# A change to a kernel

A Trainium2 kernel in raw Bass. Each change is traced through the code before it is run; then its result is given, and at the end why.

## The inputs

From the reference program:

~~~python
kernel_name = 'mk_gnn_resnorm_d1_gnn_r32_e8a216'
_drawn_inputs = setup_inputs
def setup_inputs(seed: int=0):
    np.random.seed(seed)
    _w = jnp.asarray
    def _rec_inputs():
        import jax
        import jax.numpy as jnp
        _gk = jax.random.key(seed)
        x = -0.0005121 + 1.001 * jax.random.normal(jax.random.fold_in(_gk, 1), (3125, 64), jnp.float32)
        _s = jax.random.randint(jax.random.fold_in(_gk, 2), (25000,), 0, 3125, jnp.int32)
        _d = jax.random.randint(jax.random.fold_in(_gk, 3), (25000,), 0, 3125, jnp.int32)
        _loop = jnp.arange(3125, dtype=jnp.int32)
        src = jnp.concatenate([_s, _d, _loop])
        dst = jnp.concatenate([_d, _s, _loop])
        _o = jnp.argsort(dst, stable=True)
        src = src[_o]
        dst = dst[_o]
        edge_weight1 = jax.random.uniform(jax.random.fold_in(_gk, 12), (53125, 1), jnp.float32, 0.0, 0.999999)
        return (x, src, dst, edge_weight1)
    x, src, dst, edge_weight1 = _rec_inputs()
    def _L0_gnn_setup():
        import jax, jax.numpy as jnp
        import numpy as np
        N_NODES = 50000
        N_EDGES = 25000
        NODE_NF = 64
        HIDDEN_NF = 128
        def _linear_params(key, fan_in, fan_out):
            kw, kb = jax.random.split(key)
            bound = 1.0 / np.sqrt(fan_in)
            W = jax.random.uniform(kw, (fan_in, fan_out), minval=-bound, maxval=bound, dtype=jnp.float32)
            b = jax.random.uniform(kb, (fan_out,), minval=-bound, maxval=bound, dtype=jnp.float32)
            return (W, b)
        key = jax.random.key(seed)
        ks = jax.random.split(key, 8)
        h = jax.random.normal(ks[0], (N_NODES, NODE_NF), dtype=jnp.float32)
        row = jax.random.randint(ks[1], (N_EDGES,), 0, N_NODES)
        col = jax.random.randint(ks[2], (N_EDGES,), 0, N_NODES)
        dist = jax.random.uniform(ks[3], (N_EDGES, 1), dtype=jnp.float32)
        eW1, eb1 = _linear_params(ks[4], 2 * NODE_NF + 1, HIDDEN_NF)
        eW2, eb2 = _linear_params(ks[5], HIDDEN_NF, HIDDEN_NF)
        nW1, nb1 = _linear_params(ks[6], HIDDEN_NF + NODE_NF, HIDDEN_NF)
        nW2, nb2 = _linear_params(ks[7], HIDDEN_NF, NODE_NF)
        return {'h': h, 'row': row, 'col': col, 'dist': dist, 'eW1': eW1, 'eb1': eb1, 'eW2': eW2, 'eb2': eb2, 'nW1': nW1, 'nb1': nb1, 'nW2': nW2, 'nb2': nb2}
    _L0_gnn_all = _L0_gnn_setup()
    _L0_gnn_in = {k: v for k, v in _L0_gnn_all.items() if k in ('eW1', 'eb1', 'eW2', 'eb2', 'nW1', 'nb1', 'nW2', 'nb2')}
    del _L0_gnn_all
    return {'x': x, 'src': src, 'dst': dst, 'edge_weight1': edge_weight1, 'L0_gnn_eW1': _L0_gnn_in['eW1'], 'L0_gnn_eb1': _L0_gnn_in['eb1'], 'L0_gnn_eW2': _L0_gnn_in['eW2'], 'L0_gnn_eb2': _L0_gnn_in['eb2'], 'L0_gnn_nW1': _L0_gnn_in['nW1'], 'L0_gnn_nb1': _L0_gnn_in['nb1'], 'L0_gnn_nW2': _L0_gnn_in['nW2'], 'L0_gnn_nb2': _L0_gnn_in['nb2']}
def setup_inputs(seed=0):
    import zlib
    import numpy as np
    out = dict(_drawn_inputs(seed))
    spreads = {}
    factors = {'edge_weight1': 39.441, 'L0_gnn_nb1': 4.257}
    for name, (base, spread) in spreads.items():
        noise = np.random.default_rng([zlib.crc32(name.encode()), seed]).standard_normal(out[name].shape)
        drawn = base * np.exp(spread * noise) if base else spread * noise
        out[name] = jnp.asarray(drawn.astype(out[name].dtype))
    for name, factor in factors.items():
        out[name] = (out[name] * factor).astype(out[name].dtype)
    return out
~~~

## The kernel

This version passes the check below. Parts that the changes do not touch are left out, as marked.

~~~python
from contextlib import ExitStack
import concourse.bass as bass
from concourse import mybir
F32 = mybir.dt.float32
BF16 = mybir.dt.bfloat16
I32 = mybir.dt.int32
ALU = mybir.AluOpType
ACT = mybir.ActivationFunctionType
AX = mybir.AxisListType
ENG = mybir.EngineType
NODES, NF, HID = 3125, 64, 128
EDGES = 53125
LO = 125
WIN = NODES // LO
EP = 125
ECOL = EDGES // EP
SLOT = 128
GT = 4
SPLITS = 3
EPS = 1e-5
ROUND = 1.5 * 2.0 ** 23
LOAD = [50, 30, 40, 46, 52, 52, 52, 52, 51]
CHUNKS = len(LOAD)
COL0 = [sum(LOAD[:k]) for k in range(CHUNKS)]
EVEN = [n + n % 2 for n in LOAD]
LEFT = WIN * (SLOT - 1)
def full_tiles(k):
    n = (EP * LOAD[k] + (LEFT if k else 0)) // SLOT
    return n + 1 - n % 2
FULL = [full_tiles(k) for k in range(CHUNKS)]
COLS = [n + WIN for n in FULL]
SURE = [-(-(EP * sum(LOAD[:k + 1]) - LEFT) // SLOT) for k in range(CHUNKS)]
FLUSH = EDGES // SLOT
TILES = FLUSH + WIN
GROUPS = TILES // GT
TABLE = 512
CMAX, NMAX, BATCH = max(COLS), max(EVEN), 6
V = 4
HALF = WIN // 2 + 1
WSPLIT = [(0, HALF), (HALF, WIN)]
RING = 6
AHEAD = 6
HOTS32 = 5
SORTS = 3
ENC = 8192
TAG = 1 << 29
assert sum(LOAD) == ECOL and TILES % GT == 0 and all(n % 2 == 0 for n in LOAD[:-1]) and V * CMAX <= 512
assert all(EP * COL0[k] // SLOT + FULL[k] <= TABLE for k in range(CHUNKS)) and EP * max(LOAD) + SLOT <= 8000
def chunk_of(g):
    for k in range(CHUNKS):
        if GT * (g + 1) <= SURE[k]:
            return k
    return CHUNKS - 1
def laid(k):
    return COLS[k] if k == CHUNKS - 1 else FULL[k]
def batches(k):
    return [(a, min(BATCH, LOAD[k] - a)) for a in range(0, LOAD[k], BATCH)]
MATCH, SCAN, TOTAL, OFFSET, SUM, SLOTS, DEST, WINDOW, SORT, READ, CARRY, CLOSE, ENCODE, NODES_OF, NODE_X, RESIDUAL, LAY = (
    "match", "scan", "total", "offset", "sum", "slots", "dest", "window", "sort", "read", "carry", "close", "encode",
    "nodes_of", "node_x", "residual", "lay")
VECTOR, TENSOR = {}, {}
def at(table, step, *parts):
    table.setdefault(step, []).extend(parts)
def sorts(k, hots, steps):
    for i, (v, t) in enumerate(zip(hots, steps)):
        at(VECTOR, v, (SORT, k, i))
        at(TENSOR, t, (SORT, k, i))
    assert len(hots) == len(steps) == len(batches(k))
def plan():
# ... lines 70 to 81 left out
    at(VECTOR, 6, (WINDOW, 2, 0))
    sorts(2, [5, 6, 6, 7, 7, 8, 8], [6, 6, 7, 7, 8, 8, 8])
    at(TENSOR, 8, (CLOSE, 2, 0))
    at(VECTOR, 7, (NODES_OF, 3, 0))
    at(VECTOR, 9, (READ, 2, 0), (MATCH, 3, 0), (SCAN, 3, 0))
    at(VECTOR, 10, (SCAN, 3, 1), (TOTAL, 3, 0), (ENCODE, 3, 0))
    at(TENSOR, 10, (OFFSET, 3, 0))
    at(VECTOR, 11, (OFFSET, 3, 0), (SUM, 3, 0))
    at(TENSOR, 11, (DEST, 3, 0))
    at(VECTOR, 12, (DEST, 3, 0), (SUM, 3, 1))
    at(TENSOR, 12, (WINDOW, 3, 0))
    at(VECTOR, 13, (WINDOW, 3, 0), (SLOTS, 3, 0), (NODES_OF, 4, 0))
    at(TENSOR, 13, (CARRY, 3, 0))
    sorts(3, [13, 14, 14, 15, 16, 16, 17, 18], [14, 15, 15, 16, 17, 17, 18, 18])
    at(TENSOR, 18, (CLOSE, 3, 0))
    at(VECTOR, 16, (ENCODE, 4, 0))
    at(VECTOR, 19, (READ, 3, 0))
    for k in range(4, CHUNKS):
        r = SURE[k - 1] // GT - 4
        at(VECTOR, r - 17, (MATCH, k, 0))
# ... lines 102 to 112 left out
        sorts(k, range(r - 10, r - 1), range(r - 9, r))
        at(TENSOR, r - 1, (CLOSE, k, 0))
        at(VECTOR, r, (READ, k, 0))
    for n in range(6):
        at(TENSOR, 84 + 2 * n, (NODE_X, n, 0))
    for i in range(4):
        at(VECTOR, 85 + 2 * i, (RESIDUAL, 0, i))
# ... lines 120 to 124 left out
assert all((READ, k, 0) in sum((VECTOR.get(s, []) for s in range(SURE[k - 1] // GT - 3)), []) for k in range(1, CHUNKS))
CODED = {0: (0, COL0[1]), 1: (COL0[1], COL0[2]), 2: (COL0[2], COL0[3]), 3: (COL0[3], COL0[4]), 4: (COL0[4], ECOL)}
CODED_STEP = {5: 2, 11: 3, 17: 4}
BAT0 = [sum(len(batches(j)) for j in range(k)) for k in range(CHUNKS)]
FLUSH_GROUP = FLUSH // GT
TIGHT = FLUSH_GROUP - 4
SPANS = [(max(0, GT * n - FLUSH % GT), GT * n + GT - FLUSH % GT) for n in range(TILES // GT - FLUSH_GROUP)]
assert SPANS[-1][1] == WIN
PAIRS = [(b, min(b + 2, WIN)) for b in range(0, WIN, 2)]
PAIR_SPANS = [(a, min(a + 4, len(PAIRS))) for a in range(0, len(PAIRS), 4)]
PARTS = [(s, b, min(b + 4, WIN)) for s in range(1, SPLITS) for b in range(0, WIN, 4)]
USE_PQ = len(PAIR_SPANS)
USE_PARTS = USE_PQ + len(PAIRS)
USES = USE_PARTS + len(PARTS)
def part_use(s, b1):
    if s == 0:
        return USE_PQ + (b1 + 1) // 2 - 1
    return USE_PARTS + PARTS.index((s, (b1 - 1) // 4 * 4, b1))
OUT_SPANS = [(0, SPANS[1][1])] + SPANS[2:]
OUTS = len(OUT_SPANS)
LAST_SPLIT = [(0, 13), (13, 21), (21, WIN)]
ACT_SQUARES = (0, 1, 3)
ROWS = [(0, 112), (112, LO)]
def build(nc, x, src, dst, edge_weight, eW1, eb1, eW2, eb2, nW1, nb1, nW2, nb2, out):
    with ExitStack() as ctx:
        def sb(name, shape, dt=F32):
            return ctx.enter_context(nc.sbuf_tensor(name, shape, dt))
        def ps(name, shape, dt=F32):
            return ctx.enter_context(nc.psum_tensor(name, shape, dt))
        def sem(name):
            return ctx.enter_context(nc.semaphore(name))
        q_table = nc.dram_tensor("q_table", [NODES, HID], F32).ap()
        slot_table = nc.dram_tensor("slot_table", [1 + SPLITS, TABLE, SLOT], BF16).ap()
# ... lines 158 to 172 left out
        before = sb("before", [128, 128])
        ones = sb("ones", [128, 128])
# ... lines 175 to 182 left out
        n1a_sb = sb("n1a_sb", [HID, HID])
# ... lines 184 to 192 left out
        agg = [sb(f"agg{i}", [HID, NODES]) for i in range(2)]
# ... lines 194 to 203 left out
        in_win = sb("in_win", [EP, WIN * NMAX], BF16)
        count = sb("count", [EP, WIN * NMAX], BF16)
# ... lines 206 to 226 left out
        hT = load_hot_sb[:, 0:4 * GT * LO].rearrange("p (n l) -> p n l", n=4)
        hid_sb = load_hot_sb[:, 4 * GT * LO:6 * GT * LO].rearrange("p (n l) -> p n l", n=2)
# ... lines 229 to 243 left out
        hT_first = sb("hT_first", [HID, LO])
        n2_sum = sb("n2_sum", [HID, 1])
        yc = x_sb[:].rearrange("p (b f) -> p b f", b=WIN)
        square = sb("square", [LO, NF])
        squared = sb("squared", [LO, GT, NF])
        stat = sb("stat", [LO, 4, WIN])
        eps_sb = sb("eps_sb", [LO, 1])
        sort_ps = [ps(f"sort_ps{i}", [128, V, 128]) for i in range(2)]
        flat_ps = [t[:].rearrange("p v c -> p (v c)") for t in sort_ps]
        layT_ps = [t[0:CMAX, 0:256].bitcast(BF16).rearrange("p (v s) -> p v s", v=1 + SPLITS) for t in flat_ps]
        restT_ps = [t[0:V * WIN, 256:320].bitcast(BF16) for t in flat_ps]
        earlier_ps = [t[0:EP, 0:WIN] for t in flat_ps]
        all_ps = [t[0:EP, 32:32 + WIN] for t in flat_ps]
        dest_ps = [t[0:V * WIN, 64:65] for t in flat_ps]
        upto_ps = [t[0:WIN, 66:67] for t in flat_ps]
        window_ps = [t[0:1, 128:256] for t in flat_ps]
        pre_ps = [ps(f"pre_ps{i}", [128, 512]) for i in range(2)]
        e_ps = [ps(f"e_ps{i}", [128, 512]) for i in range(2)]
        seg_ps = [ps(f"seg_ps{i}", [128, 512]) for i in range(2)]
        y_banks = [e_ps[1], seg_ps[1], pre_ps[0], e_ps[0], seg_ps[1], pre_ps[0]]
        hid_banks = [flat_ps[0], flat_ps[1]] * 3 + [pre_ps[1]]
        work_ps = [pre_ps[0], pre_ps[1], e_ps[0], e_ps[1]]
        names = ("src_in src_rest_in dst_in w_landed x_in w1_in b2_in_sem w2_in nodes_in iotas_ready fills_ready zeros_ready "
                 "v_done ident_ready consts_ready agg_clear work_ready work_read wc_in "
                 "b2_ps_ready b2_copied q_stored enc_ready load_ready "
                 "totals_ready offsets_ready dest_ready dests_ready upto_ready window_ready window_read rest_ready restT_ps_ready restT_ready "
                 "to_ready hots_ready sort_mm sorted_ready index_ready sort_read w_split w_parted "
                 "hot_ready layT_ps_ready layT_ready hotT_ready hot32_ready step_ready pre_ready h1_ready e_ready e2_ready seg_ready "
                 "agg_added agg_whole hx_ps_ready hx_ready x_centred hid_ps_ready hid_summed hid_ready y_ready y_read ln_var ln_squares ln_sd ln_done out_stored").split()
        (src_in, src_rest_in, dst_in, w_landed, x_in, w1_in, b2_in_sem, w2_in, nodes_in, iotas_ready, fills_ready, zeros_ready,
         v_done, ident_ready, consts_ready, agg_clear, work_ready, work_read, wc_in,
         b2_ps_ready, b2_copied, q_stored, enc_ready, load_ready,
         totals_ready, offsets_ready, dest_ready, dests_ready, upto_ready, window_ready, window_read, rest_ready, restT_ps_ready, restT_ready,
         to_ready, hots_ready, sort_mm, sorted_ready, index_ready, sort_read, w_split, w_parted,
         hot_ready, layT_ps_ready, layT_ready, hotT_ready, hot32_ready, step_ready, pre_ready, h1_ready, e_ready, e2_ready, seg_ready,
         agg_added, agg_whole, hx_ps_ready, hx_ready, x_centred, hid_ps_ready, hid_summed, hid_ready, y_ready, y_read, ln_var, ln_squares, ln_sd, ln_done, out_stored) = (
            sem(n) for n in names)
        rows_in = [sem(f"rows_in{i}") for i in range(RING)]
        lay_stored = [sem(f"lay_stored{i}") for i in range(2)]
        slots_in = [sem(f"slots_in{i}") for i in range(AHEAD)]
        HOTS = 1 + V
        FILLS = 7
        def first_done(m):
            return (step_ready, m + 1) if m <= TIGHT else (pre_ready, m - TIGHT)
        def second_done(m):
            return (step_ready, m + 3) if m < TIGHT - 1 else (e_ready, m - TIGHT + 2)
        def seg_done(m):
            return (step_ready, m + 5) if m < TIGHT - 3 else (seg_ready, m - TIGHT + 4)
        def seg_bank(m):
            return seg_ps[m % 2 if m < TIGHT else 0]
        def table(t, t0, n, width):
            flat = t[:].rearrange("p t e -> p (t e)")
            at = slice(t0 * width, (t0 + n) * width) if isinstance(t0, int) else bass.ds(t0 * width, n * width)
            return flat[:, at].rearrange("p (t e) -> p t e", e=width)
        def windows_of(t, n):
            b0, b1 = SPANS[n]
            return t[:, 0:(b1 - b0) * LO].rearrange("p (b l) -> p b l", b=b1 - b0)
        block = ctx.enter_context(nc.Block())
        @block.sync
        def _(sp):
            def load_nodes(c0, c1, landed):
                for a, b in ROWS:
                    sp.dma_start(src_i[a:b, c0:c1], src.rearrange("(p t) -> p t", p=EP)[a:b, c0:c1]).then_inc(landed, 16)
            load_nodes(*CODED[0], src_in)
            for a, b in ROWS:
                sp.dma_start(w_in[a:b, :], edge_weight.rearrange("(p t) o -> p (t o)", p=EP)[a:b, :]).then_inc(w_landed, 16)
            for a, b in ROWS:
                sp.dma_start(dst_i[a:b, :], dst.rearrange("(p t) -> p t", p=EP)[a:b, :]).then_inc(dst_in, 16)
            load_nodes(COL0[1], ECOL, src_rest_in)
            sp.dma_start(eb1_sb[:], eb1.rearrange("(f a) -> f a", a=1)).then_inc(w2_in, 16)
            sp.dma_start(bw_in[:, 0, :], eb2.rearrange("(a f) -> a f", a=1)).then_inc(b2_in_sem, 16)
            sp.dma_start(bw_in[:, 1, :], eW1[2 * NF:2 * NF + 1, :]).then_inc(b2_in_sem, 16)
            sp.dma_start(w2_sb[:], eW2).then_inc(w2_in, 16)
            for e in range(2):
                sp.dma_start(n1x_sb[NF * e:NF * e + NF, e, :], nW1[0:NF, :]).then_inc(nodes_in, 16)
            sp.dma_start(n1a_sb[:], nW1[NF:NF + HID, :]).then_inc(nodes_in, 16)
            sp.dma_start(nb1_sb[:], nb1.rearrange("(f a) -> f a", a=1)).then_inc(nodes_in, 16)
            sp.dma_start(n2_sb[:], nW2).then_inc(nodes_in, 16)
            sp.dma_start(nb2_sb[:], nb2.rearrange("(a f) -> a f", a=1).to_broadcast([LO, NF])).then_inc(nodes_in, 16)
            q_rows_out = q_table.rearrange("(p b) f -> p b f", b=WIN)
            for n0, n1 in ((0, 7), (7, len(PAIRS))):
                sp.wait_ge(work_read, USE_PQ + n1)
                b0, b1 = PAIRS[n0][0], PAIRS[n1 - 1][1]
                for a, b in ROWS:
                    sp.dma_start(q_rows_out[a:b, b0:b1, :], q_sb[a:b, b0:b1, :]).then_inc(q_stored, 16)
            sp.wait_ge(b2_copied, SPLITS)
            sp.dma_start(p_table[LO:128].rearrange("p b s f -> p b (s f)"),
                         bw_part[:, 1].rearrange("p s f -> p (s f)").unsqueeze(1).to_broadcast([SPLITS, WIN, SPLITS * HID])) \
                .then_inc(wc_in, 16)
            by_tile = slot_table.rearrange("v t s -> t v s")
            def store_slots(k):
                n = FULL[k]
                sp.wait_ge(layT_ready, k + 1)
                t0 = nc.values_load_multi_w_load_instructions(
                    queue_i[0:1, k:k + 1], engines=(ENG.SP,), min_val=0, max_val=EP * COL0[k] // SLOT,
                    skip_runtime_bounds_check_because="no more full tiles than edges / 128")[1][0] if k else 0
                where = bass.ds(t0, n) if k else slice(0, n)
                sp.dma_start(by_tile[where], layT[0:n]).then_inc(lay_stored[k % 2], 16)
                sp.wait_ge(lay_stored[k % 2], 16 * (k // 2 + 1))
                if k == CHUNKS - 1:
                    sp.dma_start(by_tile[FLUSH:TILES], layT[n:n + WIN]).then_inc(lay_stored[1 - k % 2], 16)
                    sp.wait_ge(lay_stored[1 - k % 2], 16 * ((k - 1) // 2 + 2))
            for g in range(GROUPS):
                if g == 0 or chunk_of(g) != chunk_of(g - 1):
                    store_slots(chunk_of(g))
                if g >= AHEAD:
                    sp.wait_ge(*first_done(g - AHEAD))
                    sp.wait_ge(hotT_ready, g - AHEAD + 1)
                slots = slot_table[:, GT * g:GT * g + GT, :].rearrange("v t s -> v (t s)")
                sp.dma_start(lo_wide[:, g % AHEAD, :], slots[0:1].to_broadcast([128, GT * SLOT])).then_inc(slots_in[g % AHEAD], 16)
                sp.dma_start(hotT[LO:128, g % AHEAD, :], slots[1:1 + SPLITS]).then_inc(slots_in[g % AHEAD], 16)
            for i, (b0, b1) in enumerate(LAST_SPLIT):
                sp.wait_ge(ln_done, i + 1)
                for a, b in ROWS:
                    sp.dma_start(out.rearrange("(p b) f -> p b f", b=WIN)[a:b, b0:b1, :],
                                 yc[a:b, b0:b1, :]).then_inc(out_stored, 16)
            sp.wait_ge(out_stored, 32 * len(LAST_SPLIT))
        @block.scalar
        def _(act):
            A = nc.scalar
# ... lines 364 to 368 left out
            def clear(t):
                A.activation(t[:], ones[:, 0:1].to_broadcast([HID, NODES]), ACT.Copy, scale=0.0).then_inc(agg_clear, 1)
            act.wait_ge(fills_ready, 1)
            clear(agg[0])
            def twice(values):
                return values.unsqueeze(2).to_broadcast([EP, values.shape[1], 2])
            def high(t, a, b):
                return t[:, a:b].bitcast(BF16).rearrange("p (c e) -> p c e", e=2)[:, :, 1]
            def load_twice(v, a, b):
                t = w_in if v == 0 else enc_i[:, v - 1, :]
                A.activation(load[:, a:b, v, :], twice(high(t, a, b)), ACT.Copy).then_inc(load_ready, 1)
            def load_coded(k):
                act.wait_ge(enc_ready, k + 1)
                for v in range(1, V):
                    load_twice(v, *CODED[k])
            def split_weights(k):
                n, c = FULL[k], laid(k)
                bank = sort_ps[k % 2]
                act.wait_ge(sort_read, k + 1)
                if k:
                    act.wait_ge(layT_ps_ready, k)
                A.activation(lay[:, 1, 0:c], bank[:, 0, 0:c], ACT.Copy)
                if k < CHUNKS - 1:
                    A.activation(rest[:], bank[:, :, n:n + WIN], ACT.Copy).then_inc(rest_ready, 1)
                act.wait_ge(w_split, k + 1)
                A.activation(lay[:, 0, 0:c], lo_i[:, 0:c], ACT.Copy)
                A.activation(lay[:, 2:4, 0:c], w_rest[:, 1:3, 0:c], ACT.Copy).then_inc(w_parted, 1)
            def turn_lay(k):
                act.wait_ge(layT_ps_ready, k + 1)
                if k:
                    act.wait_ge(lay_stored[(k - 1) % 2], 16 * ((k - 1) // 2 + 1))
                A.activation(layT[0:laid(k)], layT_ps[k % 2][0:laid(k)], ACT.Copy).then_inc(layT_ready, 1)
            def turn_rest(k):
                act.wait_ge(restT_ps_ready, k)
                A.activation(restT[:], restT_ps[(k - 1) % 2], ACT.Copy).then_inc(restT_ready, 1)
# ... lines 404 to 420 left out
            def copy_part(i):
                s, b0, b1 = PARTS[i]
                act.wait_ge(work_ready, USE_PARTS + i + 1)
                A.activation(p_table[0:LO, b0:b1, s, :],
                             work_ps[(USE_PARTS + i) % 4][0:LO, 0:(b1 - b0) * HID].rearrange("p (b f) -> p b f", b=b1 - b0),
                             ACT.Copy).then_inc(work_read, 1)
# ... lines 427 to 444 left out
            def convert(g):
                act.wait_ge(hot_ready, g + 1)
                if g >= HOTS32:
                    act.wait_ge(*seg_done(g - HOTS32))
                A.activation(hot32[:, g % HOTS32], hot[:, g % 3, :, 0:LO], ACT.Copy).then_inc(hot32_ready, 1)
            def silu1(m):
                act.wait_ge(*first_done(m))
                if m >= 2:
                    act.wait_ge(*second_done(m - 2))
                A.activation(h1[:, m % 2, :], pre_ps[m % 2][:], ACT.Silu, bias=eb1_sb[:, 0:1]).then_inc(h1_ready, 1)
            def silu2(m):
                act.wait_ge(*second_done(m))
                if m >= 2:
                    act.wait_ge(*seg_done(m - 2))
                A.activation(e2[:, m % 2, :], e_ps[m % 2][:], ACT.Silu).then_inc(e2_ready, 1)
            def node_x(n):
                b0, b1 = SPANS[n]
                act.wait_ge(hx_ps_ready, n + 1)
                act.wait_ge(q_stored, 64)
                A.activation(hx[:, b0 * LO:b1 * LO], hid_banks[n][:, 0:(b1 - b0) * LO], ACT.Copy).then_inc(hx_ready, 1)
            def hidden(n):
                b0, b1 = SPANS[n]
                if n == 0:
                    act.wait_ge(nodes_in, 96)
                if n < 6:
                    act.wait_ge(hid_summed, n + 1)
                    before_silu = hid_sb[:, n % 2, :]
                else:
                    act.wait_ge(hid_ps_ready, n + 1)
                    before_silu = hid_banks[n]
                if n >= 5:
                    act.wait_ge(y_ready, n - 4)
                A.activation(hT[:, n % 4, 0:(b1 - b0) * LO] if n else hT_first[:], before_silu[:, 0:(b1 - b0) * LO], ACT.Silu,
                             bias=nb1_sb[:, 0:1]).then_inc(hid_ready, 1)
            def squares(i):
                act.wait_ge(y_read, i + 1)
                for b in range(*OUT_SPANS[i]):
                    summed = sum(OUT_SPANS[j][1] - OUT_SPANS[j][0] for j in ACT_SQUARES if j < i) + b - OUT_SPANS[i][0]
                    act.wait_ge(ln_var, summed)
                    A.activation(square[:], yc[:, b, :], ACT.Square, accum_out=stat[:, 1, b:b + 1]).then_inc(ln_var, 1)
            def deviation(i):
                b0, b1 = LAST_SPLIT[i]
                act.wait_ge(ln_var, sum(OUT_SPANS[j][1] - OUT_SPANS[j][0] for j in ACT_SQUARES if OUT_SPANS[j][1] <= b1))
                act.wait_ge(ln_squares, sum(1 for j in range(OUTS) if j not in ACT_SQUARES and OUT_SPANS[j][1] <= b1))
                A.activation(stat[:, 2, b0:b1], stat[:, 1, b0:b1], ACT.Sqrt, bias=eps_sb[:, 0:1],
                             scale=1.0 / NF).then_inc(ln_sd, 1)
            for m in range(GROUPS):
                if m > TIGHT:
# ... lines 493 to 520 left out
            hidden(4)
            squares(0)
            hidden(5)
            squares(1)
            hidden(6)
            act.wait_ge(fills_ready, FILLS)
            deviation(0)
            squares(3)
            deviation(1)
            deviation(2)
        @block.gpsimd
        def _(pool):
            P = nc.gpsimd
            P.iota(part_i[:], pattern=[[0, 1]], base=0, channel_multiplier=1).then_inc(iotas_ready, 1)
            P.iota(iota_i[:], pattern=[[1, 512]], base=0, channel_multiplier=0).then_inc(iotas_ready, 1)
            P.iota(dest_i[:], pattern=[[128, V], [1, WIN]], base=0, channel_multiplier=0).then_inc(iotas_ready, 1)
            fills = [(ones[:], 1.0), (ones3[:], 1.0), (run_prev[:], 0.0), (carried[:], 0.0), (win_b[:, ECOL:ECOL + 1], -1.0),
                     (queue_f[:], 0.0), (eps_sb[:], EPS)]
            zeros = [(w1_sb[NF:2 * NF, :, 0, :], 0.0), (w1_sb[0:NF, :, 1, :], 0.0), (xT[NF:2 * NF, len(PAIRS) - 1, :], 0.0),
                     (n1x_sb[NF:2 * NF, 0, :], 0.0), (n1x_sb[0:NF, 1, :], 0.0)]
            P.memset(fills[0][0], 1.0).then_inc(fills_ready, 1)
            pool.wait_ge(fills_ready, 1)
            for n, (t, value) in enumerate(zeros):
                pool.wait_ge(zeros_ready, n)
                P.memset(t, value).then_inc(zeros_ready, 1)
            pool.wait_ge(zeros_ready, len(zeros))
            for n, (t, value) in enumerate(fills):
                if n:
                    pool.wait_ge(fills_ready, n)
                    P.memset(t, value).then_inc(fills_ready, 1)
            pool.wait_ge(q_stored, 64)
            for g in range(GROUPS):
                if g == 0 or chunk_of(g) != chunk_of(g - 1):
                    pool.wait_ge(index_ready, chunk_of(g) + 1)
                if g >= RING and g % 2 == 0:
                    pool.wait_ge(*first_done(g + 1 - RING))
                for j in range(GT):
                    P.indirect_dma_start(
                        q_rows[:, g % RING, j, :], None, q_table,
                        bass.IndirectOffsetOnAxis(ap=q_index[:, GT * g + j:GT * g + j + 1], axis=0)
                    ).then_inc(rows_in[g % RING], 16)
        @block.tensor
        def _(pe):
            def mm(o, lhsT, rhs, start, stop, **kw):
                return nc.tensor.matmul(o, lhsT, rhs, start=start, stop=stop, **kw)
            def sort(k, i):
                c, n = COLS[k], BAT0[k] + i
                a, m = batches(k)[i]
                if i == 0:
                    pe.wait_ge(window_read, k + 1)
                pe.wait_ge(hots_ready, HOTS * n + HOTS)
                for b in range(m):
                    last = mm(sort_ps[k % 2][:, :, 0:c], row_hot[:, n % SORTS, b, :], load_hot[:, n % SORTS, b, :, 0:c],
                              a + b == 0, k == 0 and a + b == LOAD[k] - 1)
                last.then_inc(sort_mm, 1)
# ... lines 576 to 644 left out
            def p_parts(n):
                for _ in range(n):
                    p_part(next(parts))
# ... lines 648 to 686 left out
            def second_layer(m):
                pe.wait_ge(h1_ready, m + 1)
                if m >= 2:
                    pe.wait_ge(e2_ready, m - 1)
                mm(e_ps[m % 2][:], ones3[:], b2_rows[:].rearrange("p j f -> p (j f)"), True, False)
                for j in range(GT):
                    last = mm(e_ps[m % 2][:, j * HID:(j + 1) * HID], h1[:, m % 2, j * 128:(j + 1) * 128], w2_sb[:],
                              False, j == GT - 1)
                return last
            def segment(m):
                pe.wait_ge(e2_ready, m + 1)
                pe.wait_ge(hot32_ready, m + 1)
                if m >= TIGHT:
                    pe.wait_ge(agg_added, m * GT)
                elif m >= 2:
                    pe.wait_ge(agg_added, (m - 1) * GT)
                for j in range(GT):
                    last = mm(seg_bank(m)[:, j * LO:(j + 1) * LO], e2[:, m % 2, j * HID:(j + 1) * HID],
                              hot32[:, m % HOTS32, j, :], True, True)
                return last
            def x_part(n, stop):
                b0, b1 = SPANS[n]
                out = windows_of(hid_banks[n], n)
                firsts = [b0 + (b0 + e) % 2 for e in range(2) if b0 + (b0 + e) % 2 < b1]
                for first in firsts:
                    q0, q1 = first // 2, (b1 - 1 - first) // 2 + first // 2 + 1
                    last = mm(out[:, first - b0:b1 - b0:2, :], n1x_sb[:, first % 2, :], xT[:, q0:q1, :],
                              first == firsts[0], stop and first == firsts[-1])
                return last
            def node_x(n):
                pe.wait_ge(layT_ready, CHUNKS)
                pe.wait_ge(nodes_in, 96)
                pe.wait_ge(zeros_ready, 5)
                if n >= 2:
                    pe.wait_ge(hx_ready, n - 1)
                x_part(n, True).then_inc(hx_ps_ready, 1)
            def hidden(n):
                b0, b1 = SPANS[n]
                if n < 2:
                    pe.wait_ge(hx_ready, 6)
                elif n < 6:
                    pe.wait_ge(hid_summed, n - 1)
                pe.wait_ge(agg_whole, n + 1)
                pe.wait_ge(agg_added, GT * (FLUSH_GROUP + n + 1))
                mm(hid_banks[n][:, 0:(b1 - b0) * LO], n1a_sb[:], agg[0][:, b0 * LO:b1 * LO], n < 6, True) \
                    .then_inc(hid_ps_ready, 1)
            def node_out(i):
                b0, b1 = OUT_SPANS[i]
                n = i + 1
                pe.wait_ge(hid_ready, n + 1)
                if i == 0:
                    pe.wait_ge(x_centred, 1)
                if i >= 4:
                    pe.wait_ge(y_read, i - 2)
                for b in range(b0, b1):
                    at = b - SPANS[n][0]
                    h = hT_first[:] if at < 0 else hT[:, n % 4, at * LO:(at + 1) * LO]
                    last = mm(y_banks[i][0:LO, (b - b0) * NF:(b - b0 + 1) * NF], h, n2_sb[:], True, True)
                last.then_inc(y_ready, 1)
            p_parts(2)
            part(LAY, 0, 0)
# ... lines 748 to 758 left out
            for m in range(GROUPS):
# ... lines 760 to 777 left out
                if m == GROUPS - 1:
                    pe.wait_ge(y_read, 1)
                if m > TIGHT:
                    second_layer(m).then_inc(e_ready, 1)
# ... lines 782 to 788 left out
            segment(GROUPS - 1).then_inc(seg_ready, 1)
            hidden(5)
            node_out(1)
            x_part(6, False)
            hidden(6)
            for i in range(2, OUTS):
                node_out(i)
        @block.vector
        def _(dve):
            D = nc.vector
            steps = [0]
            def mark(ins):
                steps[0] += 1
                ins.then_inc(v_done, 1)
                return steps[0]
            def done(step):
                dve.wait_ge(v_done, step)
            def then(ins):
                done(mark(ins))
# ... lines 808 to 823 left out
            def nodes(a, b):
                then(D.tensor_copy(node_f[:, a:b], src_i[:, a:b]))
                then(D.tensor_scalar(lo_t[:, a:b], node_f[:, a:b], 1.0 / WIN, -(WIN // 2) / WIN, ALU.mult, ALU.add))
                then(D.tensor_scalar(lo_f[:, a:b], lo_t[:, a:b], ROUND, -ROUND, ALU.add, ALU.add))
                then(D.scalar_tensor_tensor(win_b[:, a:b], lo_f[:, a:b], -float(WIN), node_f[:, a:b], ALU.mult, ALU.add))
            def encode(a, b):
                bits = w_in[:, a:b].bitcast(I32)
                mark(D.tensor_scalar(enc_t[:, 0, a:b], bits, 15, 16, ALU.bitwise_and, ALU.logical_shift_left))
                mark(D.tensor_scalar(enc_t[:, 1, a:b], lo_f[:, a:b], float(1 << 20), float(TAG + (1 << 20)), ALU.mult, ALU.add))
                then(D.tensor_scalar(enc_i[:, 1, a:b], bits, 12, 0x0FFF0000, ALU.logical_shift_left, ALU.bitwise_and))
                mark(D.tensor_scalar(enc_i[:, 0, a:b], dst_i[:, a:b], 16, TAG, ALU.logical_shift_left, ALU.bitwise_or))
                mark(D.tensor_scalar(enc_i[:, 1, a:b], enc_i[:, 1, a:b], TAG, None, ALU.bitwise_or))
                D.tensor_tensor(enc_i[:, 2, a:b], enc_t[:, 0, a:b], enc_t[:, 1, a:b], ALU.bitwise_or).then_inc(enc_ready, 1)
            added, picked, scanned = {}, {}, {}
            def part(name, k, i):
# ... lines 839 to 849 left out
                        iota_w[:].unsqueeze(2).to_broadcast(shape), ALU.is_equal))
                elif name == SCAN:
                    a, b = (m * w for w in WSPLIT[i])
                    done(scanned[k, 0])
                    scanned[k, i + 1] = mark(D.tensor_tensor_scan(
                        count[:, a:b], ones[0:EP, 0:1].to_broadcast([EP, b - a]), in_win[:, a:b], 0.0, ALU.mult, ALU.add))
                elif name == TOTAL:
                    done(scanned[k, 2])
                    mark(D.tensor_copy(run_end[:], count3[:, :, m - 1]))
# ... lines 859 to 881 left out
                elif name == SUM:
# ... lines 883 to 887 left out
                                p3[h], count3[:, :, a:b], base[:].unsqueeze(2).to_broadcast([EP, WIN, b - a]), ALU.add))
                    a, b = halves[i]
                    done(added[i])
                    then(D.tensor_tensor(p3[i], p3[i], win3[:, :, a:b], ALU.mult))
                    picked[i] = mark(D.tensor_reduce(slot[:, a:b], p3[i].rearrange("p b t -> p t b"), AX.X, ALU.add))
                elif name == SLOTS:
                    done(picked[1])
# ... lines 895 to 951 left out
            def queue(k):
                if k and k not in starts:
                    starts[k] = nc.values_load_multi_w_load_instructions(
                        queue_i[0:1, k:k + 1], engines=(ENG.DVE,), min_val=0, max_val=EP * COL0[k] // SLOT,
                        skip_runtime_bounds_check_because="no more full tiles than edges / 128")[1][0]
                return starts.get(k, 0)
            def pairs(ap):
                return ap.rearrange("p v (a b) -> p v a b", b=2)
# ... lines 960 to 967 left out
                def iota(width):
                    return iota0_b[0:EP, 0:width].rearrange("p (a b) -> p a b", b=2).unsqueeze(1) \
                        .to_broadcast([EP, m, width // 2, 2])
                def each(t, width):
                    return t.unsqueeze(2).to_broadcast([EP, m, width // 2, 2])
# ... lines 973 to 1016 left out
            def one_hots(g):
                if g >= 3:
                    dve.wait_ge(hot32_ready, g - 2)
                D.tensor_tensor(pairs(hot[:, g % 3]),
                                iota1_b[:].rearrange("p (a b) -> p a b", b=2)[:, 0:63].unsqueeze(1).to_broadcast([128, GT, 63, 2]),
                                lo2[:, GT * g:GT * g + GT, :].unsqueeze(2).to_broadcast([128, GT, 63, 2]),
                                ALU.is_equal).then_inc(hot_ready, 1)
            def one_hots_turned(g):
                dve.wait_ge(slots_in[g % AHEAD], 32 * (g // AHEAD + 1))
                D.tensor_scalar(hotT[0:LO, g % AHEAD, :], lo_wide[0:LO, g % AHEAD, :], next_p[0:LO, 0:1], None,
                                ALU.is_equal).then_inc(hotT_ready, 1)
            def add_segments(m):
                if m <= FLUSH_GROUP:
                    windows = nc.values_load_multi_w_load_instructions(
                        agg_at[0:1, GT * m:GT * m + GT], engines=(ENG.DVE,), min_val=0, max_val=(WIN - 1) * LO,
                        skip_runtime_bounds_check_because="a window's number is a count of 24 comparisons")[1]
                    dve.wait_ge(*seg_done(m))
                    for j in range(GT):
                        if m * GT + j >= 2:
                            dve.wait_ge(agg_added, m * GT + j - 1)
                        o = agg[j % 2][:, bass.ds(windows[j], LO)]
                        D.tensor_tensor(o, o, seg_bank(m)[:, j * LO:(j + 1) * LO], ALU.add).then_inc(agg_added, 1)
                else:
                    dve.wait_ge(agg_whole, m - FLUSH_GROUP + 1)
                    dve.wait_ge(*seg_done(m))
                    for j in range(GT):
                        o = agg[0][:, (GT * m + j - FLUSH) * LO:(GT * m + j - FLUSH + 1) * LO]
                        D.tensor_tensor(o, o, seg_bank(m)[:, j * LO:(j + 1) * LO], ALU.add).then_inc(agg_added, 1)
            def merge(n):
                b0, b1 = SPANS[n]
                dve.wait_ge(agg_added, GT * (FLUSH_GROUP + 1))
                o = agg[0][:, b0 * LO:b1 * LO]
                D.tensor_tensor(o, o, agg[1][:, b0 * LO:b1 * LO], ALU.add).then_inc(agg_whole, 1)
            def add_x(n):
                b0, b1 = SPANS[n]
                if n < 2:
                    dve.wait_ge(hx_ready, 6)
                else:
                    dve.wait_ge(hid_ready, n - 1)
                dve.wait_ge(hid_ps_ready, n + 1)
                D.tensor_tensor(hid_sb[:, n % 2, 0:(b1 - b0) * LO], hid_banks[n][:, 0:(b1 - b0) * LO], hx[:, b0 * LO:b1 * LO],
                                ALU.add).then_inc(hid_summed, 1)
            def add_out(i):
                b0, b1 = OUT_SPANS[i]
                w = b1 - b0
                if i == 0:
                    dve.wait_ge(x_centred, 1)
                dve.wait_ge(y_ready, i + 1)
                D.tensor_tensor(yc[:, b0:b1, :], yc[:, b0:b1, :],
                                y_banks[i][0:LO, 0:w * NF].rearrange("p (b f) -> p b f", b=w), ALU.add).then_inc(y_read, 1)
            def squares(i):
                b0, b1 = OUT_SPANS[i]
                dve.wait_ge(y_read, i + 1)
                then(D.tensor_tensor(squared[:, 0:b1 - b0, :], yc[:, b0:b1, :], yc[:, b0:b1, :], ALU.mult))
                D.tensor_reduce(stat[:, 1, b0:b1], squared[:, 0:b1 - b0, :], AX.X, ALU.add).then_inc(ln_squares, 1)
                dve.wait_ge(ln_squares, sum(1 for j in range(i + 1) if j not in ACT_SQUARES))
            def scale(i):
                b0, b1 = LAST_SPLIT[i]
                dve.wait_ge(ln_sd, i + 1)
                then(D.reciprocal(stat[:, 0, b0:b1], stat[:, 2, b0:b1]))
                D.tensor_tensor(yc[:, b0:b1, :], yc[:, b0:b1, :],
                                stat[:, 0, b0:b1].unsqueeze(2).to_broadcast([LO, b1 - b0, NF]), ALU.mult).then_inc(ln_done, 1)
            dve.wait_ge(fills_ready, FILLS)
            dve.wait_ge(src_in, 32)
# ... lines 1081 to 1124 left out
            add_x(4)
            add_segments(GROUPS - 1)
            add_x(5)
            for i in range(1, OUTS):
                add_out(i)
                if i not in ACT_SQUARES:
                    squares(i)
            for i in range(len(LAST_SPLIT)):
                scale(i)
_INS = ["x", "src", "dst", "edge_weight1", "L0_gnn_eW1", "L0_gnn_eb1", "L0_gnn_eW2", "L0_gnn_eb2",
        "L0_gnn_nW1", "L0_gnn_nb1", "L0_gnn_nW2", "L0_gnn_nb2"]
def kernel(**inputs):
# ... lines 1137 to 1142 left out
    for name in _INS:
        a = _np.ascontiguousarray(inputs[name])
        arrays[f"in_{name}_dram"] = a
        args.append(nc.dram_tensor(f"in_{name}_dram", a.shape, _mybir.dt.from_np(a.dtype), kind="ExternalInput").ap())
    args.append(nc.dram_tensor("out_0_dram", (NODES, NF), _mybir.dt.float32, kind="ExternalOutput").ap())
# ... lines 1148 to 1151 left out
~~~

## The check

Each version is built for the chip and then run in the instruction-level simulator with its race detector on. The run must end, and the outputs must be finite and agree with the reference within bounds. A version can fail by a data race, a semaphore race, a deadlock, NaN or inf, wrong values, a read of memory that it has not written, or a refusal by the build. The simulator fills memory that was never written with NaN and refuses most reads of bytes that still belong to an earlier tile.

## Change 1, to the kernel above

~~~diff
--- before.py
+++ after.py
@@ -19,7 +19,7 @@
 SPLITS = 3
 EPS = 1e-5
 ROUND = 1.5 * 2.0 ** 23
-LOAD = [50, 30, 40, 46, 52, 52, 52, 52, 51]
+LOAD = [50, 30, 40, 42, 54, 52, 52, 52, 53]
 CHUNKS = len(LOAD)
 COL0 = [sum(LOAD[:k]) for k in range(CHUNKS)]
 EVEN = [n + n % 2 for n in LOAD]
@@ -82,20 +82,21 @@
     at(VECTOR, 6, (WINDOW, 2, 0))
     sorts(2, [5, 6, 6, 7, 7, 8, 8], [6, 6, 7, 7, 8, 8, 8])
     at(TENSOR, 8, (CLOSE, 2, 0))
-    at(VECTOR, 7, (NODES_OF, 3, 0))
-    at(VECTOR, 9, (READ, 2, 0), (MATCH, 3, 0), (SCAN, 3, 0))
-    at(VECTOR, 10, (SCAN, 3, 1), (TOTAL, 3, 0), (ENCODE, 3, 0))
-    at(TENSOR, 10, (OFFSET, 3, 0))
-    at(VECTOR, 11, (OFFSET, 3, 0), (SUM, 3, 0))
-    at(TENSOR, 11, (DEST, 3, 0))
-    at(VECTOR, 12, (DEST, 3, 0), (SUM, 3, 1))
-    at(TENSOR, 12, (WINDOW, 3, 0))
-    at(VECTOR, 13, (WINDOW, 3, 0), (SLOTS, 3, 0), (NODES_OF, 4, 0))
-    at(TENSOR, 13, (CARRY, 3, 0))
-    sorts(3, [13, 14, 14, 15, 16, 16, 17, 18], [14, 15, 15, 16, 17, 17, 18, 18])
-    at(TENSOR, 18, (CLOSE, 3, 0))
+    at(VECTOR, 7, (NODES_OF, 3, 0), (MATCH, 3, 0))
+    at(VECTOR, 8, (SCAN, 3, 0))
+    at(VECTOR, 9, (READ, 2, 0), (SCAN, 3, 1), (TOTAL, 3, 0))
+    at(TENSOR, 9, (OFFSET, 3, 0))
+    at(VECTOR, 10, (OFFSET, 3, 0), (SUM, 3, 0), (ENCODE, 3, 0))
+    at(TENSOR, 10, (DEST, 3, 0))
+    at(VECTOR, 11, (DEST, 3, 0), (SUM, 3, 1))
+    at(TENSOR, 11, (WINDOW, 3, 0))
+    at(VECTOR, 12, (WINDOW, 3, 0), (SLOTS, 3, 0))
+    at(TENSOR, 12, (CARRY, 3, 0))
+    sorts(3, [12, 13, 13, 14, 15, 16, 17], [13, 14, 14, 15, 16, 17, 17])
+    at(TENSOR, 17, (CLOSE, 3, 0))
+    at(VECTOR, 11, (NODES_OF, 4, 0))
     at(VECTOR, 16, (ENCODE, 4, 0))
-    at(VECTOR, 19, (READ, 3, 0))
+    at(VECTOR, 18, (READ, 3, 0))
     for k in range(4, CHUNKS):
         r = SURE[k - 1] // GT - 4
         at(VECTOR, r - 17, (MATCH, k, 0))
@@ -113,7 +114,7 @@
         sorts(k, range(r - 10, r - 1), range(r - 9, r))
         at(TENSOR, r - 1, (CLOSE, k, 0))
         at(VECTOR, r, (READ, k, 0))
-    for n in range(6):
+    for n in range(7):
         at(TENSOR, 84 + 2 * n, (NODE_X, n, 0))
     for i in range(4):
         at(VECTOR, 85 + 2 * i, (RESIDUAL, 0, i))
@@ -248,6 +249,7 @@
         squared = sb("squared", [LO, GT, NF])
         stat = sb("stat", [LO, 4, WIN])
         eps_sb = sb("eps_sb", [LO, 1])
+        root = sb("root", [LO, 1])
         sort_ps = [ps(f"sort_ps{i}", [128, V, 128]) for i in range(2)]
         flat_ps = [t[:].rearrange("p v c -> p (v c)") for t in sort_ps]
         layT_ps = [t[0:CMAX, 0:256].bitcast(BF16).rearrange("p (v s) -> p v s", v=1 + SPLITS) for t in flat_ps]
@@ -257,11 +259,12 @@
         dest_ps = [t[0:V * WIN, 64:65] for t in flat_ps]
         upto_ps = [t[0:WIN, 66:67] for t in flat_ps]
         window_ps = [t[0:1, 128:256] for t in flat_ps]
+        one_ps = [t[0:EP, 511:512] for t in flat_ps]
         pre_ps = [ps(f"pre_ps{i}", [128, 512]) for i in range(2)]
         e_ps = [ps(f"e_ps{i}", [128, 512]) for i in range(2)]
         seg_ps = [ps(f"seg_ps{i}", [128, 512]) for i in range(2)]
         y_banks = [e_ps[1], seg_ps[1], pre_ps[0], e_ps[0], seg_ps[1], pre_ps[0]]
-        hid_banks = [flat_ps[0], flat_ps[1]] * 3 + [pre_ps[1]]
+        hid_banks = [flat_ps[0], flat_ps[1]] * 3 + [flat_ps[0]]
         work_ps = [pre_ps[0], pre_ps[1], e_ps[0], e_ps[1]]
         names = ("src_in src_rest_in dst_in w_landed x_in w1_in b2_in_sem w2_in nodes_in iotas_ready fills_ready zeros_ready "
                  "v_done ident_ready consts_ready agg_clear work_ready work_read wc_in "
@@ -269,14 +272,14 @@
                  "totals_ready offsets_ready dest_ready dests_ready upto_ready window_ready window_read rest_ready restT_ps_ready restT_ready "
                  "to_ready hots_ready sort_mm sorted_ready index_ready sort_read w_split w_parted "
                  "hot_ready layT_ps_ready layT_ready hotT_ready hot32_ready step_ready pre_ready h1_ready e_ready e2_ready seg_ready "
-                 "agg_added agg_whole hx_ps_ready hx_ready x_centred hid_ps_ready hid_summed hid_ready y_ready y_read ln_var ln_squares ln_sd ln_done out_stored").split()
+                 "agg_added agg_whole hx_ps_ready hx_ready x_centred hid_ps_ready hid_summed hid_ready y_ready y_read ln_var ln_squares ln_sd ln_done ln_inverse ln_first out_stored").split()
         (src_in, src_rest_in, dst_in, w_landed, x_in, w1_in, b2_in_sem, w2_in, nodes_in, iotas_ready, fills_ready, zeros_ready,
          v_done, ident_ready, consts_ready, agg_clear, work_ready, work_read, wc_in,
          b2_ps_ready, b2_copied, q_stored, enc_ready, load_ready,
          totals_ready, offsets_ready, dest_ready, dests_ready, upto_ready, window_ready, window_read, rest_ready, restT_ps_ready, restT_ready,
          to_ready, hots_ready, sort_mm, sorted_ready, index_ready, sort_read, w_split, w_parted,
          hot_ready, layT_ps_ready, layT_ready, hotT_ready, hot32_ready, step_ready, pre_ready, h1_ready, e_ready, e2_ready, seg_ready,
-         agg_added, agg_whole, hx_ps_ready, hx_ready, x_centred, hid_ps_ready, hid_summed, hid_ready, y_ready, y_read, ln_var, ln_squares, ln_sd, ln_done, out_stored) = (
+         agg_added, agg_whole, hx_ps_ready, hx_ready, x_centred, hid_ps_ready, hid_summed, hid_ready, y_ready, y_read, ln_var, ln_squares, ln_sd, ln_done, ln_inverse, ln_first, out_stored) = (
             sem(n) for n in names)
         rows_in = [sem(f"rows_in{i}") for i in range(RING)]
         lay_stored = [sem(f"lay_stored{i}") for i in range(2)]
@@ -353,7 +356,7 @@
                 sp.dma_start(lo_wide[:, g % AHEAD, :], slots[0:1].to_broadcast([128, GT * SLOT])).then_inc(slots_in[g % AHEAD], 16)
                 sp.dma_start(hotT[LO:128, g % AHEAD, :], slots[1:1 + SPLITS]).then_inc(slots_in[g % AHEAD], 16)
             for i, (b0, b1) in enumerate(LAST_SPLIT):
-                sp.wait_ge(ln_done, i + 1)
+                sp.wait_ge(*((ln_done, i) if i else (ln_first, 1)))
                 for a, b in ROWS:
                     sp.dma_start(out.rearrange("(p b) f -> p b f", b=WIN)[a:b, b0:b1, :],
                                  yc[a:b, b0:b1, :]).then_inc(out_stored, 16)
@@ -466,15 +469,10 @@
                 b0, b1 = SPANS[n]
                 if n == 0:
                     act.wait_ge(nodes_in, 96)
-                if n < 6:
-                    act.wait_ge(hid_summed, n + 1)
-                    before_silu = hid_sb[:, n % 2, :]
-                else:
-                    act.wait_ge(hid_ps_ready, n + 1)
-                    before_silu = hid_banks[n]
+                act.wait_ge(hid_summed, n + 1)
                 if n >= 5:
                     act.wait_ge(y_ready, n - 4)
-                A.activation(hT[:, n % 4, 0:(b1 - b0) * LO] if n else hT_first[:], before_silu[:, 0:(b1 - b0) * LO], ACT.Silu,
+                A.activation(hT[:, n % 4, 0:(b1 - b0) * LO] if n else hT_first[:], hid_sb[:, n % 2, 0:(b1 - b0) * LO], ACT.Silu,
                              bias=nb1_sb[:, 0:1]).then_inc(hid_ready, 1)
             def squares(i):
                 act.wait_ge(y_read, i + 1)
@@ -521,9 +519,10 @@
             hidden(4)
             squares(0)
             hidden(5)
-            squares(1)
             hidden(6)
             act.wait_ge(fills_ready, FILLS)
+            A.activation(root[:], eps_sb[:], ACT.Sqrt)
+            squares(1)
             deviation(0)
             squares(3)
             deviation(1)
@@ -559,6 +558,10 @@
                         q_rows[:, g % RING, j, :], None, q_table,
                         bass.IndirectOffsetOnAxis(ap=q_index[:, GT * g + j:GT * g + j + 1], axis=0)
                     ).then_inc(rows_in[g % RING], 16)
+            b0, b1 = LAST_SPLIT[0]
+            pool.wait_ge(ln_inverse, 1)
+            P.tensor_tensor(yc[:, b0:b1, :], yc[:, b0:b1, :],
+                            stat[:, 0, b0:b1].unsqueeze(2).to_broadcast([LO, b1 - b0, NF]), ALU.mult).then_inc(ln_first, 1)
         @block.tensor
         def _(pe):
             def mm(o, lhsT, rhs, start, stop, **kw):
@@ -704,14 +707,14 @@
                     last = mm(seg_bank(m)[:, j * LO:(j + 1) * LO], e2[:, m % 2, j * HID:(j + 1) * HID],
                               hot32[:, m % HOTS32, j, :], True, True)
                 return last
-            def x_part(n, stop):
+            def x_part(n):
                 b0, b1 = SPANS[n]
                 out = windows_of(hid_banks[n], n)
                 firsts = [b0 + (b0 + e) % 2 for e in range(2) if b0 + (b0 + e) % 2 < b1]
                 for first in firsts:
                     q0, q1 = first // 2, (b1 - 1 - first) // 2 + first // 2 + 1
                     last = mm(out[:, first - b0:b1 - b0:2, :], n1x_sb[:, first % 2, :], xT[:, q0:q1, :],
-                              first == firsts[0], stop and first == firsts[-1])
+                              first == firsts[0], first == firsts[-1])
                 return last
             def node_x(n):
                 pe.wait_ge(layT_ready, CHUNKS)
@@ -719,16 +722,16 @@
                 pe.wait_ge(zeros_ready, 5)
                 if n >= 2:
                     pe.wait_ge(hx_ready, n - 1)
-                x_part(n, True).then_inc(hx_ps_ready, 1)
+                x_part(n).then_inc(hx_ps_ready, 1)
             def hidden(n):
                 b0, b1 = SPANS[n]
                 if n < 2:
-                    pe.wait_ge(hx_ready, 6)
-                elif n < 6:
+                    pe.wait_ge(hx_ready, len(SPANS))
+                else:
                     pe.wait_ge(hid_summed, n - 1)
                 pe.wait_ge(agg_whole, n + 1)
                 pe.wait_ge(agg_added, GT * (FLUSH_GROUP + n + 1))
-                mm(hid_banks[n][:, 0:(b1 - b0) * LO], n1a_sb[:], agg[0][:, b0 * LO:b1 * LO], n < 6, True) \
+                mm(hid_banks[n][:, 0:(b1 - b0) * LO], n1a_sb[:], agg[0][:, b0 * LO:b1 * LO], True, True) \
                     .then_inc(hid_ps_ready, 1)
             def node_out(i):
                 b0, b1 = OUT_SPANS[i]
@@ -789,7 +792,6 @@
             segment(GROUPS - 1).then_inc(seg_ready, 1)
             hidden(5)
             node_out(1)
-            x_part(6, False)
             hidden(6)
             for i in range(2, OUTS):
                 node_out(i)
@@ -850,9 +852,15 @@
                         iota_w[:].unsqueeze(2).to_broadcast(shape), ALU.is_equal))
                 elif name == SCAN:
                     a, b = (m * w for w in WSPLIT[i])
+                    one = ones[0:EP, 0:1]
+                    if k >= 2:
+                        one = one_ps[k % 2]
+                        if i == 0:
+                            dve.wait_ge(w_parted, k - 1)
+                            then(D.tensor_copy(one, ones[0:EP, 0:1]))
                     done(scanned[k, 0])
                     scanned[k, i + 1] = mark(D.tensor_tensor_scan(
-                        count[:, a:b], ones[0:EP, 0:1].to_broadcast([EP, b - a]), in_win[:, a:b], 0.0, ALU.mult, ALU.add))
+                        count[:, a:b], one.to_broadcast([EP, b - a]), in_win[:, a:b], 0.0, ALU.mult, ALU.add))
                 elif name == TOTAL:
                     done(scanned[k, 2])
                     mark(D.tensor_copy(run_end[:], count3[:, :, m - 1]))
@@ -888,7 +896,8 @@
                                 p3[h], count3[:, :, a:b], base[:].unsqueeze(2).to_broadcast([EP, WIN, b - a]), ALU.add))
                     a, b = halves[i]
                     done(added[i])
-                    then(D.tensor_tensor(p3[i], p3[i], win3[:, :, a:b], ALU.mult))
+                    mark(D.tensor_tensor(p3[i][:, 0:HALF], p3[i][:, 0:HALF], win3[:, 0:HALF, a:b], ALU.mult))
+                    then(D.tensor_tensor(p3[i][:, HALF:WIN], p3[i][:, HALF:WIN], win3[:, HALF:WIN, a:b], ALU.mult))
                     picked[i] = mark(D.tensor_reduce(slot[:, a:b], p3[i].rearrange("p b t -> p t b"), AX.X, ALU.add))
                 elif name == SLOTS:
                     done(picked[1])
@@ -1050,7 +1059,7 @@
             def add_x(n):
                 b0, b1 = SPANS[n]
                 if n < 2:
-                    dve.wait_ge(hx_ready, 6)
+                    dve.wait_ge(hx_ready, len(SPANS))
                 else:
                     dve.wait_ge(hid_ready, n - 1)
                 dve.wait_ge(hid_ps_ready, n + 1)
@@ -1070,10 +1079,13 @@
                 then(D.tensor_tensor(squared[:, 0:b1 - b0, :], yc[:, b0:b1, :], yc[:, b0:b1, :], ALU.mult))
                 D.tensor_reduce(stat[:, 1, b0:b1], squared[:, 0:b1 - b0, :], AX.X, ALU.add).then_inc(ln_squares, 1)
                 dve.wait_ge(ln_squares, sum(1 for j in range(i + 1) if j not in ACT_SQUARES))
+            def inverse(i):
+                b0, b1 = LAST_SPLIT[i]
+                dve.wait_ge(ln_sd, i + 1)
+                D.reciprocal(stat[:, 0, b0:b1], stat[:, 2, b0:b1]).then_inc(ln_inverse, 1)
             def scale(i):
                 b0, b1 = LAST_SPLIT[i]
-                dve.wait_ge(ln_sd, i + 1)
-                then(D.reciprocal(stat[:, 0, b0:b1], stat[:, 2, b0:b1]))
+                dve.wait_ge(ln_inverse, i + 1)
                 D.tensor_tensor(yc[:, b0:b1, :], yc[:, b0:b1, :],
                                 stat[:, 0, b0:b1].unsqueeze(2).to_broadcast([LO, b1 - b0, NF]), ALU.mult).then_inc(ln_done, 1)
             dve.wait_ge(fills_ready, FILLS)
@@ -1125,11 +1137,16 @@
             add_x(4)
             add_segments(GROUPS - 1)
             add_x(5)
-            for i in range(1, OUTS):
+            add_out(1)
+            add_x(6)
+            for i in range(2, OUTS):
                 add_out(i)
                 if i not in ACT_SQUARES:
                     squares(i)
-            for i in range(len(LAST_SPLIT)):
+                if i == 4:
+                    inverse(0)
+            for i in range(1, len(LAST_SPLIT)):
+                inverse(i)
                 scale(i)
 _INS = ["x", "src", "dst", "edge_weight1", "L0_gnn_eW1", "L0_gnn_eb1", "L0_gnn_eW2", "L0_gnn_eb2",
         "L0_gnn_nW1", "L0_gnn_nb1", "L0_gnn_nW2", "L0_gnn_nb2"]
~~~

### Trace

1. The hunks in order.
 - `LOAD` is re-cut, which moves COL0, FULL, COLS, SURE, CMAX, NMAX, CODED and the batches.
 - Chunk 3's plan moves earlier, and `NODE_X` gains n=6.
 - New names are `root`, `one_ps` (column 511 of each sort bank), `ln_inverse` and `ln_first`; `hid_banks[6]` becomes `flat_ps[0]`.
 - SP waits `ln_first` for the first output part and `ln_done >= i` for the others.
 - ACT `hidden` always reads `hid_sb`; a dummy Sqrt is added and `squares(1)` moves later.
 - Pool scales windows 0 to 13.
 - PE: `x_part` loses `stop`, and `hidden` always starts its group.
 - DVE: the scan reads its ones from PSUM, the SUM product is split, reciprocals move to `inverse`, and `add_x(6)` is added.

2. Do the new sizes hold? The sum is 50+30+40+42+54+52+52+52+53 = 425 = ECOL. All but the last are even. For 54, (6750+3175)//128 = 77, already odd, so COLS is 102. For 53, 9800//128 = 76, which becomes 77, also 102. Thus V*CMAX = 408 <= 512. The last chunk gives 46500//128 + 77 = 440 <= 512, and 6750+128 < 8000. The odd last chunk pads to column 426, which is the filled `win_b[:, ECOL:ECOL+1]`. The asserts hold. SBUF growth is some hundreds of bytes in the printed tensors; the total cannot be formed.

3. Does chunk 3's plan keep its batches? 42/6 = 7 batches, and both lists have 7 entries. Chunk 8 (53) and chunk 4 (54) each have 9, matching `range(r - 10, r - 1)`. The READ assert: SURE[1]=54 allows steps up to 9, and READ(2) is at 9; SURE[2]=93 allows up to 19, and READ(3) is at 18; for k=4, r = 134//4-4 = 29, and READ(4) is allowed at 29.

4. Can the hot ring of three stall? Batch i=3 (vector 14) reuses the slot of i=0 (tensor 13); i=4 (15) that of i=1 (tensor 14); i=6 (17) that of i=3 (tensor 15). Tensor 17 takes i=5 and i=6, whose hots are at vector 16 and 17. The PE step is never ahead of its hots and each reuse follows an earlier tensor step. The body of the vector `sort` is left out, so its exact waits are not seen.

5. Does MATCH(3) at step 7 destroy something? `in_win` was last needed by chunk 2's sums, before its sorts start at vector 5. NODES_OF(3) precedes MATCH(3) in the same list. MATCH(3) now precedes READ(2); later chunks already ran MATCH(k) before READ(k-1) (old chunk 4: 13 against 19). MATCH(4) is at 12, after `SUM,3,1` at 11, and NODES_OF(4) is at 11. ENCODE(3) at 10 stays fourth in the `enc_ready` count.

6. Is `one_ps` legal and initialised? It is fp32 at column 511, partitions 0 to 124. The PSUM page of the Trainium skill permits VectorE 4-byte writes there and at most one PSUM tensor input; the scan has one, with `in_win` in SBUF. `then(D.tensor_copy(one, ...))` writes it and waits before both halves read. Other views of the bank stop at column 319, or, in sort, at v=3, c<=101, column 485; hidden blocks end at 499. Nobody overwrites 511, and a matmul start clears bits rather than data.

7. Can that access meet another engine in the same bank? The page warns that different columns still collide. `w_parted >= k-1` is met after `split_weights(k-2)`, so ACT's reads of sorted columns are over. That wait alone does not cover the later LAY(k-2) transpose, nor `turn_lay`, nor `turn_rest`, in bank k%2. Is there another order? SP stores slots only after `layT_ready`, and DVE `one_hots_turned(g)` waits `slots_in`. For k=3 the scan is at step 8, while chunk 1 starts at g=6 (4*7 > 25), so that chain covers it if g is handled near step g. For k=5, MATCH is at 25 against chunk 3's first group 23; for k=6, 38 against 33. For k=4, MATCH is at 12 and chunk 2 starts at group 13, so it is close; the scan's step and the loop body are left out, as are CARRY's and LAY's. This remains an open possibility, not a shown race.

8. Can the new `w_parted` wait hang? SCAN(3) at 8 needs READ(1), which the assert puts by step 2. SCAN(4) needs READ(2) at 9. READ(0) must be earlier than chunk 2's scan, whose step is left out. All are earlier in DVE's own order, and `split_weights` needs `sort_read` and `w_split` from them plus the previous chunk's transposes.

9. Is the split SUM product ordered? The first piece is `mark`ed and the second waits a count that includes it, on one engine. Slices 0:13 and 13:25 cover all 25 windows. The reduce follows.

10. Does node_x(6) fit? x_part(6) has firsts [22, 21], xT ranges 11:13 and 10:12, output columns 1,3 and 0,2: complete. It waits `hx_ready >= 5`, so bank 0's use by n=4 has been copied. `hidden(0)` and `add_x(0)` wait `len(SPANS)` = 7, so ACT must run node_x(6); its dispatch and `hx`'s size are left out. The step is 84+12 = 96, below GROUPS = 110.

11. Does the tail order the new hidden(6)? PE waits `hid_summed >= 5`, so add_x(4) has read bank 0. `add_x(6)` waits `hid_ready >= 5`, so hidden(4) has read `hid_sb[:, 0]`. ACT hidden(6) waits `hid_summed >= 7` and `y_ready >= 2`, freeing hT slot 2 from node_out(1). DVE does add_out(1) before add_x(6); PE does node_out(1) before hidden(6), and node_out(1) needs only `hid_ready >= 3`. No cycle. The new start=True is right because x now comes through `hx`.

12. Does normalization order hold? ACT runs squares(1) after y_read 2, then deviation(0) with ln_var 9 and ln_squares 1, before squares(3). DVE's inverse(0), after squares(4), waits ln_sd 1: available. Deviation(1) needs ln_var 13 and ln_squares 2, both reachable. `root` reads `eps_sb` after the fills; no one reads `root`.

13. Is Pool's multiply safe? It waits `ln_inverse >= 1`, which follows ln_sd and all squares over windows 0 to 13. All operands are SBUF. DVE scales 13:21 and 21:25, disjoint. SP waits `ln_first` for part 0, `ln_done` 1 and 2 for the others, exactly what scale(1) and scale(2) give.

14. The riskiest access is `one_ps` in a shared bank. `w_parted` closes the sort reads, column 511 excludes overlap, and the slot chain appears to order the layout transpose. The tightest place is chunk 4. No certain fault appears, so the forecast is a pass, with a PSUM bank race as the main alternative.

Verdict before the run: it passes the check (chance of passing: 69 in 100).

### Result

The version failed with a data race.

~~~text
PsumBankConflict: PSUM bank conflict (core 0): DVE WRITE(sort_ps1) and the earlier Activation READ(sort_ps1) both use PSUM bank 1, partitions 0-31, and nothing orders them: the earlier instruction is Activation instruction #94 and engine DVE is only synchronized with Activation instructions through #91.
Prior Instruction I-774 : ACT Activation wait:S[restT_ps_ready]>=2 out=[dt.bfloat16@restT_set:[[128, 100], [1, 128]]] in=[dt.bfloat16@sort_ps1_set+512:[[1024, 100], [1, 128]], 0, 1, 0] func=ActivationFunctionType.Copy  update:S[restT_ready]++1
Current Instruction I-16655 : DVE TensorCopy wait:S[w_parted]>=2 out=[dt.float32@sort_ps1_set+511:[[512, 125], [1, 1]]] in=[dt.float32@ones_set:[[128, 125], [1, 1]]]  update:S[v_done]++1
~~~

## Trying a fix

Step 7 found that `w_parted` leaves `turn_rest` uncovered. In the message, Activation #94 is `turn_rest(2)`, reading sort_ps1 after `restT_ps_ready` 2; DVE, ordered only through #91, writes column 511 in SCAN(3) after `w_parted` 2. The slot chain misses it; the repair needs `restT_ready` k-1, and takes `layT_ready` likewise.

~~~diff
--- before.py
+++ after.py
@@ -858,4 +858,7 @@
                         if i == 0:
                             dve.wait_ge(w_parted, k - 1)
+                            if k >= 3:
+                                dve.wait_ge(restT_ready, k - 1)
+                                dve.wait_ge(layT_ready, k - 1)
                             then(D.tensor_copy(one, ones[0:EP, 0:1]))
                     done(scanned[k, 0])
~~~

The waits put the PSUM write after `turn_rest(k - 1)` and `turn_lay(k - 2)`, the remaining Activation reads of that bank and the transposes feeding them. Chunk 2 drew no conflict, so it keeps its wait. The risk is a deadlock at chunk 4: CARRY(3) is at tensor step 12, and SCAN(4) likely at vector step 13. Omitted dispatch and the tail could also hide a second fault. A pass is more likely than not. Chance of passing: 66 in 100.

The patched version passed the check.

The pass confirms that the pair the message names is now ordered and that the feared deadlock at chunk 4 does not occur; the patched version was not run on a chip. The patch cures the fault and keeps ones in PSUM. What it gives up is that, at chunks 3 and 4, the scan may no longer run beside the earlier rest copy. The cause's "`layT_ready` likewise" is not proven to be needed: the message names only the rest read. Taking the transposes as covered rests on left-out tensor lines, and taking these two copies as the only remaining Activation reads of the bank rests on left-out scalar lines.

## Why change 1 failed

PSUM is guarded by bank and quadrant, so the new write had to be ordered against every access that another engine makes there, at whatever column. The kernel before change 1 scanned with ones from SBUF, so SCAN made no such PSUM write.

On a chip, if the two overlap, the Trainium skill's PSUM page gives `PSUM_COLLISION` with a wrong ACT read, so restT and the carried slots would likely be wrong; the write may land intact. Not run on a chip.

The trace in hindsight. Step 7 had the right access and even wrote that "That wait alone does not cover" `turn_rest`. It then let "that chain covers it" stand for every later reader. The slot chain passes through `layT_ready`, incremented by `turn_lay`; by itself that gives no order after `turn_rest(2)`, and the place of the two calls in ACT's loop is not printed. It also argued from "if g is handled near step g", which is no wait, and looked for the tight place at chunk 4, while chunk 3 failed.

The printed lines pointed to it, though the loop bodies are left out: the only wait added before the copy is `w_parted`, `turn_rest` increments `restT_ready`, and the plan puts `(SCAN, 3, 0)` at 8, before `(READ, 2, 0)` at 9, so READ(2) cannot supply the order.

Step 14 dropped the rest read that step 7 had named: "the slot chain appears to order the layout transpose" says nothing of it. It again set the tightest place at chunk 4. The race kept as alternative was the real one, without its pair fixed.

To carry over. When an edit adds an access to a PSUM bank that other engines use in several stages, list every access they make to that bank in the same quadrants, and check that waits, direct or through a chain, order each one against the new access, disjoint columns notwithstanding.
